# A change to a kernel

A Trainium2 kernel in raw Bass. Each change is traced through the code before it is run; then its result is given, and at the end why.

## The inputs

From the reference program:

~~~python
kernel_name = 'mk_conv_attn_hybrid_d4_conv_nchw512_r4_017889'
~~~

The reference program's inputs, by name, type and shape:

~~~text
x: float32 [8, 128, 16, 16]
L0_conv_Wq: float32 [16, 128]
L0_conv_bq: float32 [16]
L0_conv_Wk: float32 [16, 128]
L0_conv_bk: float32 [16]
L0_conv_Wv: float32 [128, 128]
L0_conv_bv: float32 [128]
L0_conv_gamma: float32 [1]
L0_conv_Wf: float32 [128, 128]
L0_conv_bn_w: float32 [128]
L0_conv_bn_b: float32 [128]
L0_conv_bn_mean: float32 [128]
L0_conv_bn_var: float32 [128]
L1_conv_Wq: float32 [64, 128]
L1_conv_bq: float32 [64]
L1_conv_Wk: float32 [64, 128]
L1_conv_bk: float32 [64]
L1_conv_Wv: float32 [128, 128]
L1_conv_bv: float32 [128]
L1_conv_Ws: float32 [16, 128]
L1_conv_bs: float32 [16]
L1_conv_We: float32 [16, 128]
L1_conv_be: float32 [16]
L2_attn_Wq: float32 [128, 128]
L2_attn_bq: float32 [128]
L2_attn_Wk: float32 [128, 128]
L2_attn_bk: float32 [128]
L2_attn_Wv: float32 [128, 128]
L2_attn_bv: float32 [128]
L2_attn_Wo: float32 [128, 128]
L2_attn_bo: float32 [128]
L2_ffn_gate_w: float32 [128, 8]
L2_ffn_gate_b: float32 [8]
L2_ffn_w1: float32 [8, 128, 512]
L2_ffn_b1: float32 [8, 512]
L2_ffn_w2: float32 [8, 512, 128]
L2_ffn_b2: float32 [8, 128]
L3_attn_Wq: float32 [128, 128]
L3_attn_Wkv: float32 [128, 256]
L3_attn_Wo: float32 [128, 128]
L3_attn_bo: float32 [128]
L3_ffn_router_w: float32 [128, 8]
L3_ffn_w1: float32 [8, 128, 256]
L3_ffn_w2: float32 [8, 256, 128]
L3_ffn_w3: float32 [8, 128, 256]
~~~

## The kernel

This version passes the check below. Parts that the changes do not touch are left out, as marked.

~~~python
from contextlib import ExitStack
import numpy as np
import concourse.bass as bass
from concourse import mybir
F32 = mybir.dt.float32
F32R = mybir.dt.float32r
BF16 = mybir.dt.bfloat16
ALU = mybir.AluOpType
ACT = mybir.ActivationFunctionType
AX = mybir.AxisListType
P = 128
B = 8
N = 256
S = N // P
T = B * N
# ... lines 16 to 18 left out
E = 8
# ... lines 20 to 22 left out
CH = 512
NCH = T // CH
BLK = B * P
FREE_W = 2
FREE_ACC = 2
FREE_H = 3
FREE_Y = NCH + 1
BN_EPS = 1e-5
LN_EPS = 1e-5
PACK = [
# ... lines 33 to 35 left out
    ("Wqkv2", 3 * P), ("Wqk2r", 2 * P), ("Wo2", P), ("gate2", E),
    ("Wq3", 2 * P), ("Wk3", 2 * P), ("Wv3", P), ("Wo3", P), ("router3", E), ("kmask", 1),
    ("bqkv2", 3 * P), ("bqk2r", 2 * P), ("bo2", P), ("gateb2", E),
# ... lines 39 to 46 left out
class Chain:
    def __init__(self, engine, sem):
        self.engine, self.sem, self.base, self.n, self.total = engine, sem, None, 0, 0
    def done(self, ins):
        ins.then_inc(self.sem, 1)
        self.n += 1
        return ins
    def wait(self):
        if self.base is None:
            self.engine.wait_ge(self.sem, self.total + self.n)
        else:
            self.engine.wait_ge(self.sem, self.base + self.n)
# ... lines 59 to 65 left out
def build(nc, a, out):
    ctx = ExitStack()
    with ctx:
        def sb(name, shape, dt=F32):
            return ctx.enter_context(nc.sbuf_tensor(name, shape, dt))
        def sem(name):
            return ctx.enter_context(nc.semaphore(name))
        ps = ctx.enter_context(nc.psum_tensor("ps", [P, 8, CH], F32))
# ... lines 74 to 91 left out
        acc = sb("acc", [P, T])
        gd = nc.dram_tensor("gates_scratch", [2, E, T], F32, kind="Internal").ap()
# ... lines 94 to 98 left out
        s_w, s_w2, s_id = sem("packed_loaded"), sem("rest_loaded"), sem("identb_ready")
        s_set_pe, s_set_v, s_set_p = sem("setup_pe"), sem("setup_dve"), sem("setup_pool")
        s_rot = sem("rotated_ready")
        dve_s, pool_s = sem("dve_steps"), sem("pool_steps")
        xs = own("xs", [P, 2, CH])
# ... lines 104 to 106 left out
        q0 = own("q0", [KD, 2, CH])
        k0 = own("k0", [KD, 2, CH])
# ... lines 109 to 113 left out
        x1 = own("x1", [P, 2, CH])
        pr1 = own("pr1", [P, 2, 4, 272])
        ke1 = own("ke1", [KD, 2, CH])
# ... lines 117 to 123 left out
        names = ("xs0 xs1 qkp qk0 vtp vt0 ep nm ex an atp at0a at0v fp x1 prp pr kep ke z ez vd e1p nm1 ex1 a1 "
                 "a1p aT1 tp tdone").split()
        m = {n: sem("l01_" + n) for n in names}
# ... lines 127 to 137 left out
        def _(sp):
            early = AT["bias1"][1]
            sp.dma_start(w[:, 0:early], a["pack"][:, 0:early]).then_inc(s_w, 16)
            def images_in(p, i):
                sp.dma_start(xs[:, p, :].rearrange("c (b n) -> c b n", b=2),
# ... lines 143 to 145 left out
            sp.dma_start(w[:, early:], a["pack"][:, early:]).then_inc(s_w2, 16)
            for p in range(2):
                sp.wait_ge(m["fp"], p + 1)
                images_in(p, 2 + p)
        @block.gpsimd
        def _(pool):
# ... lines 152 to 154 left out
            chp.done(pool.tensor_scalar(bn_s[:], wc("bn_var"), BN_EPS, None, ALU.add))
# ... lines 156 to 160 left out
            for dst, plain, swapped in ((wb2, "Wqkv2", "Wqk2r"), (bb2, "bqkv2", "bqk2r")):
                for i, (c_, s_) in enumerate((("cosq", "sinq"), ("cosk", "sink"))):
# ... lines 163 to 171 left out
                    chp.done(pool.tensor_tensor(o, o, turned, ALU.add))
# ... lines 173 to 175 left out
            pool.memset(acc[:], 0.0).then_inc(s_rot, 1)
        @block.tensor
        def _(pe):
# ... lines 179 to 243 left out
            with pe.Fori(0, 2) as j:
                in_step((projections, energies, transposes, fused, projections1, keys1, energies1, transposes1, tokens), j)
        @block.scalar
        def _(act):
# ... lines 248 to 252 left out
            def exponentials(p, i):
                act.wait_ge(m["nm"], i + 1)
                for c in range(4):
                    act.activation(A0[:, p, c, :], bank(p, c // 2)[:, (c % 2) * N:(c % 2 + 1) * N], ACT.Exp,
                                   bias=nm0[:, p, c:c + 1], accum_out=sm0[:, p, c:c + 1]).then_inc(m["ex"], 1)
# ... lines 258 to 274 left out
            with act.Fori(0, 2) as j:
                in_step((values, exponentials, copy, norm_relu, gate_exp, keys1, exponentials1), j)
        @block.vector
        def _(dve):
# ... lines 279 to 286 left out
            dve.tensor_scalar(bn_t[:], bn_t[:], bn_s[:], wc("bn_b"), ALU.mult, ALU.add).then_inc(s_set_v, 1)
            def queries_keys(p, i):
                dve.wait_ge(m["qkp"], i + 1)
                dve.tensor_scalar(q0[:, p, :], bank(p, 0)[0:KD], wc("bq0", rows=KD), None, ALU.add).then_inc(m["qk0"], 1)
                dve.tensor_scalar(k0[:, p, :], bank(p, 1)[0:KD], wc("bk0", rows=KD), None, ALU.add).then_inc(m["qk0"], 1)
# ... lines 292 to 295 left out
            def normalise(p, i):
                dve.wait_ge(m["ex"], 4 * i + 4)
# ... lines 298 to 303 left out
            def projected1(p, i):
                dve.wait_ge(m["prp"], i + 1)
                dve.tensor_tensor(pr1[:, p], banks(p, 0, 4)[:, :, 0:272], wc("bias1")[:, None].to_broadcast([P, 4, 272]), ALU.add).then_inc(m["pr"], 1)
# ... lines 307 to 309 left out
                dve.tensor_reduce(g1[:, p, :], qk1[:, p], AX.X, ALU.add).then_inc(m["z"], 1)
            def gate(p, i):
                dve.wait_ge(m["ez"], i + 1)
                chv.done(dve.tensor_scalar(g1[:, p, :], g1[:, p, :], 1.0, None, ALU.add))
# ... lines 314 to 333 left out
            dve.sem_inc(m["tdone"], 2)
            with dve.Fori(0, 2) as j:
# ... lines 336 to 346 left out
        ln = {n: sem("ln_" + n) for n in "var rst nrm".split()}
# ... lines 348 to 357 left out
        def ln_variance(dve, ch, s):
            ch.wait()
            dve.tensor_scalar(var[:, s, :], mv[:, s, :, 1], LN_EPS, None, ALU.add).then_inc(ln["var"], 1)
# ... lines 361 to 368 left out
        def add_bias(pool, n, name, done):
            for s in range(S):
                pool.wait_ge(ln["nrm"], S * n + s + 1)
                ts = t[:, s]
                pool.tensor_tensor(ts, ts, wc(name)[:, None].to_broadcast([P, B, P]), ALU.add).then_inc(done, 1)
# ... lines 374 to 384 left out
        m2 = {n: sem("at2_" + n) for n in "ltp lt qp qkv ep e pn pp pd red pred otp ot op done tbo".split()}
        block2 = room.enter_context(nc.Block())
        OTB2, FB2 = (0, 4), (2, 6)
        POOLS, PES = (1, 3, 4, 6, 7), (0, 2, 5)
# ... lines 389 to 394 left out
        def red_after(s, which, q):
            before = (2 * B - len(PES)) * s + B * which
            return before + len([x for x in range(q + 1) if not (which and x in PES)])
        @block2.gpsimd
        def _(pool):
# ... lines 400 to 414 left out
        def _(act):
# ... lines 416 to 423 left out
        def _(pe):
            for s in range(S):
                ln_transposes(pe, 0, m2["ltp"], s)
            pe.wait_ge(s_rot, 1)
# ... lines 428 to 458 left out
        def _(dve):
            chv.engine = dve
            def projected(s, g):
                dve.wait_ge(m2["qp"], 2 * s + g + 1)
                at = 4 * (1 - g)
                dve.tensor_tensor(qkv[:, s, 4 * g:4 * g + 4, :], ps[:, at:at + 4, 0:3 * P], bb2[:, 4 * g:4 * g + 4, :],
                                  ALU.add).then_inc(m2["qkv"], 1)
# ... lines 466 to 483 left out
                            dve.wait_ge(m2["pred"], len(PES))
                        chv.done(product(dve, s, q, prd[:, 0]))
                        chv.wait()
                        total(s, q, prd[:, 0]).then_inc(m2["red"], 1)
                        own_sums.append(red_after(s, which, q))
            def over_width(s, q, src):
                return dve.tensor_reduce(sc2[:, s, q], src.rearrange("p k (h d) -> p k h d", h=H), AX.X, ALU.add)
            def over_images(s, q, src):
                return dve.tensor_reduce(o2[:, s, q], src.rearrange("p k e -> p e k"), AX.X, ALU.add)
            def centre(s):
                dve.wait_ge(m2["red"], red_after(s, 0, B - 1))
                sc = sc2[:, s]
                chv.done(dve.tensor_reduce(mx2[:, s], sc.rearrange("p q k h -> p q h k"), AX.X, ALU.max))
                chv.wait()
                dve.tensor_tensor(sc, sc, mx2[:, s][:, :, None].to_broadcast([P, B, B, H]), ALU.subtract).then_inc(m2["ep"], 1)
            def normalise(s):
                dve.wait_ge(m2["e"], s + 1)
                chv.done(dve.tensor_reduce(mx2[:, s], sc2[:, s].rearrange("p q k h -> p q h k"), AX.X, ALU.add))
                chv.wait()
                chv.done(dve.reciprocal(mx2[:, s], mx2[:, s]))
                chv.wait()
                dve.tensor_tensor(sc2[:, s], sc2[:, s], mx2[:, s][:, :, None].to_broadcast([P, B, B, H]), ALU.mult).then_inc(m2["pn"], 1)
                dve.wait_ge(m2["pn"], s + 1)
            def add(s):
                dve.wait_ge(m2["op"], s + 1)
                dve.wait_ge(m2["tbo"], s + 1)
                ts = t[:, s]
                dve.tensor_tensor(ts, ts, ps[:, FB2[s]:FB2[s] + 2, :].rearrange("p a (b c) -> p (a b) c", c=P), ALU.add).then_inc(m2["done"], 1)
            for s in range(S):
                ln_moments(dve, chv, [s])
                ln_variance(dve, chv, s)
            for s in range(S):
                ln_apply(dve, 0, s)
            projected(0, 0)
            projected(0, 1)
            dve.wait_ge(m2["qkv"], 2)
            rounds2(0, 0, multiplied, over_width)
            centre(0)
            projected(1, 0)
            projected(1, 1)
            normalise(0)
            rounds2(0, 1, weighted, over_images)
            rounds2(1, 0, multiplied, over_width)
            centre(1)
            add(0)
            normalise(1)
            rounds2(1, 1, weighted, over_images)
            dve.wait_ge(m2["done"], 1)
            ln_moments(dve, chv, [0])
            ln_variance(dve, chv, 0)
            ln_apply(dve, 1, 0)
            add(1)
        gs = {n: sem("gate_" + n) for n in "ltp lt xl lgp ep e g gp gT st".split()}
        def gate_feature_major(xT, s):
            return xT[:].rearrange("p (b s n) -> p b s n", b=B, s=S)[:, :, s, :]
        def experts(layer, w_in, n_up, hid, gate_w, gate_b):
            hc = hid // P
            wcols = (n_up + 1) * hid
            n_bias = hc + 1 if layer == 0 else 0
            room.close()
            R = S * B
            lg = own(f"lg_{layer}", [P, R, E])
            pg = own(f"pg_{layer}", [P, R, E])
            gmx = own(f"gmx_{layer}", [P, R])
            cmp = own(f"cmp_{layer}", [P, R, E, E])
            gT = own(f"gT_{layer}", [E, S, BLK])
            wraw = own(f"wraw_{layer}", [P, 2, wcols + n_bias])
            wH = own(f"wH_{layer}", [P, 2, wcols], F32R)
            wL = own(f"wL_{layer}", [P, 2, wcols], F32R)
            bias = own(f"bias_{layer}", [P, 2, hc + 1])
            G = own(f"G_{layer}", [P, 2, T])
            hraw = own(f"hraw_{layer}", [P, 2, hc, CH])
            hH = own(f"hH_{layer}", [P, 2, hc, CH], F32R)
            hL = own(f"hL_{layer}", [P, 2, hc, CH], F32R)
            yg = own(f"yg_{layer}", [P, 2, CH])
            def rounds(engine):
                for k in range(2 * NCH):
                    yield 0, k, False
                with engine.Fori(1, E // 2 - 1) as j:
                    for k in range(2 * NCH):
# ... lines 564 to 570 stand in the diff
            blk = room.enter_context(nc.Block())
            @blk.sync
            def _(sp):
                def weights(j, p):
                    sp.wait_ge(z["split"], 2 * j + p + 1)
                    sp.dma_start(wraw[:, p, :], w_in[bass.ds(2 * j + p, 1)].rearrange("e p n -> p (e n)")).then_inc(zw[p][0], 16)
                def gates(j, p):
                    e = 2 * j + p
                    sp.wait_ge(z["yg"], NCH * e + 1)
                    for a_half in range(2):
                        c = slice(a_half * T // 2, (a_half + 1) * T // 2)
                        sp.dma_start(G[:, p, c], gd[layer][bass.ds(e, 1), c].to_broadcast([P, T // 2])).then_inc(zw[p][1 + a_half], 16)
                weights(0, 0)
                weights(0, 1)
                for s in range(S):
                    sp.wait_ge(gs["gT"], S * layer + s + 1)
                    sp.dma_start(gd[layer].rearrange("e (b s n) -> e b s n", b=B, s=S)[:, :, s, :],
                                 gT[:, s, :].rearrange("e (b n) -> e b n", b=B)).then_inc(gs["st"], 16)
                sp.wait_ge(gs["st"], 16 * S * (layer + 1))
                gates(0, 0)
                gates(0, 1)
                with sp.Fori(1, E // 2) as j:
                    for p in range(2):
                        weights(j, p)
# ... lines 595 to 601 stand in the diff
            @blk.gpsimd
            def _(pool):
                pool.sem_inc(z["split"], FREE_W)
                chp.engine = pool
                chp.done(pool.memset(cmp[:], 0.0))
                for s in range(S):
                    if layer == 1 or s == 1:
                        ln_pool(pool, nn, s)
                def lower(j, p):
# ... lines 611 to 620 stand in the diff
                if layer == 1:
                    for c in range(NCH):
                        act.wait_ge(fin["tp"], c + 1)
                        act.activation(acc[:, c * CH:(c + 1) * CH], ps[:, 4 + c, :], ACT.Copy).then_inc(fin["done"], 1)
                for s in range(S):
                    act.wait_ge(gs["ltp"], S * layer + s + 1)
                    act.activation(lnT[:, s, :], flat(ps[:, 2 * s:2 * s + 2, :]), ACT.Copy).then_inc(gs["lt"], 1)
                act.wait_ge(gs["ep"], layer + 1)
                act.activation(pg[:], lg[:], ACT.Exp).then_inc(gs["e"], 1)
                act.preload_act_table(ACT.Gelu if layer == 0 else ACT.Silu)
                for j, k, last in rounds(act):
                    item = 2 * NCH * j + k
                    act.wait_ge(z["hl"], 2 * (item - 1) + FREE_H)
                    def high(g):
                        if g == 0:
                            act.wait_ge(z["yp"], item - 1 + FREE_Y)
                        act.wait_ge(z["act"], item * hc + 2 * g + 2)
                        act.activation(hH[:, k % 2, 2 * g:2 * g + 2, :], hraw[:, k % 2, 2 * g:2 * g + 2, :], ACT.Copy).then_inc(z["hH"], 1)
                    for h in range(hc):
                        act.wait_ge(z["hp"], item * hc + h + 1)
                        if layer == 0:
                            act.activation(hraw[:, k % 2, h, :], ps[:, h, :], ACT.Gelu,
                                           bias=bias[:, k // NCH, h:h + 1]).then_inc(z["act"], 1)
                            if h >= 2:
                                high(h - 2)
                        else:
                            act.activation(hraw[:, k % 2, h, :], ps[:, 2 * h, :], ACT.Silu).then_inc(z["act"], 1)
                    if layer == 1:
                        act.wait_ge(z["yp"], item - 1 + FREE_Y)
                        for h in range(hc):
                            act.wait_ge(z["hm"], item * hc + h + 1)
                            act.activation(hH[:, k % 2, h, :], hraw[:, k % 2, h, :], ACT.Copy).then_inc(z["hH"], 1)
                    if isinstance(j, int) and item == 0:
                        for s in range(S):
                            act.wait_ge(gs["gp"], S * layer + s + 1)
                            act.activation(gT[:, s, :].rearrange("p (a b) -> p a b", a=2), ps[0:E, 4 + 2 * s:6 + 2 * s, :], ACT.Copy).then_inc(gs["gT"], 1)
            @blk.tensor
            def _(pe):
                if layer == 1:
                    for c in range(NCH):
                        for i in range(4):
                            x = pe.transpose(ps[:, 4 + c, i * P:(i + 1) * P], t[:, i % 2, 2 * c + i // 2, :], ident)
                        x.then_inc(fin["tp"], 1)
                LGB = 6
                for s in range(S):
                    ln_transposes(pe, nn, gs["ltp"], s)
                    if layer == 1 and s == 0:
                        pe.wait_ge(fin["done"], NCH)
                    if layer == 0 or s == 1:
                        for g in ((s,) if layer == 0 else range(S)):
                            pe.wait_ge(gs["lt"], S * layer + g + 1)
                            for b in range(B):
                                r = g * B + b
                                x = pe.matmul(ps[:, LGB, r * E:(r + 1) * E], lnT[:, g, b * P:(b + 1) * P], wc(gate_w), start=True, stop=True)
                x.then_inc(gs["lgp"], 1)
                def gates_transposed():
                    pe.wait_ge(gs["g"], layer + 1)
                    for s in range(S):
                        for b in range(B):
                            x = pe.transpose(ps[0:E, 4 + 2 * s + b // 4, (b % 4) * P:(b % 4 + 1) * P], lg[:, s * B + b, :], ident)
                        x.then_inc(gs["gp"], 1)
                pe.wait_ge(gs["xl"], S * (layer + 1))
                pe.sem_inc(z["yp"], FREE_Y)
                def up(j, k):
                    item, p = 2 * NCH * j + k, k // NCH % 2
                    xa, xb = xH[:, (k % NCH) * CH:(k % NCH + 1) * CH], xL[:, (k % NCH) * CH:(k % NCH + 1) * CH]
                    if k % NCH == 0:
                        pe.wait_ge(z["split"], 2 * j + k // NCH + 1 + FREE_W)
                    for h in range(hc):
                        if not (isinstance(item, int) and item == 0):
                            pe.wait_ge(z["act"] if layer == 0 else z["hm"], (item - 1) * hc + h + 1)
                        for u in range(n_up):
                            at = u * hid + h * P
                            o = ps[:, n_up * h + u, :]
                            pe.matmul(o, wH[:, p, at:at + P], xa, start=True, stop=False)
                            pe.matmul(o, wH[:, p, at:at + P], xb, start=False, stop=False)
                            x = pe.matmul(o, wL[:, p, at:at + P], xa, start=False, stop=True)
                        x.then_inc(z["hp"], 1)
                def down(j, k):
                    item, p = 2 * NCH * j + k, k // NCH
                    if isinstance(j, int) and item == 0:
                        pe.wait_ge(gs["gT"], S * (layer + 1))
                    pe.wait_ge(z["yg"], item - 1 + FREE_Y)
                    pe.wait_ge(z["hl"], 2 * (item + 1) + FREE_H)
                    for h in range(hc):
                        at = n_up * hid + h * P
                        o = ps[:, 4 + k % 2, :]
                        pe.matmul(o, wH[:, p, at:at + P], hH[:, k % 2, h, :], start=h == 0, stop=False)
                        pe.matmul(o, wH[:, p, at:at + P], hL[:, k % 2, h, :], start=False, stop=False)
# ... lines 710 to 716 stand in the diff
                        x = pe.transpose(ps[:, 6 + c % 2, i * P:(i + 1) * P], acc[:, c * CH + i * P:c * CH + (i + 1) * P], ident)
                    x.then_inc(fin["tp"], 1)
                up(0, 0)
                gates_transposed()
                for j, k, last in rounds(pe):
                    if not (last and k == 2 * NCH - 1):
                        up(j, k + 1)
                    down(j, k)
                    if layer == 0 and last and k >= NCH + 2:
                        sums_transposed(k - NCH - 2)
                if layer == 0:
                    sums_transposed(NCH - 2)
                    sums_transposed(NCH - 1)
            @blk.vector
            def _(dve):
                chv.engine = dve
                half = hc // 2
                def upper(j, p):
# ... lines 735 to 746 stand in the diff
                    ln_variance(dve, chv, s)
                for s in halves:
                    ln_apply(dve, nn, s)
                upper(0, 0)
                for s in range(S):
                    dve.wait_ge(gs["lt"], S * layer + s + 1)
                    lnv = lnT[:, s, :].rearrange("p (b n) -> p b n", b=B)
                    chv.done(dve.tensor_copy(gate_feature_major(xH, s), lnv))
                    chv.wait()
                    dve.tensor_tensor(gate_feature_major(xL, s), lnv, gate_feature_major(xH, s).bitcast(F32), ALU.subtract).then_inc(gs["xl"], 1)
                dve.wait_ge(gs["lgp"], layer + 1)
                lgb = ps[:, 6, 0:R * E].rearrange("p (r e) -> p r e", r=R)
                if gate_b is None:
                    chv.done(dve.tensor_copy(lg[:], lgb))
                else:
                    chv.done(dve.tensor_tensor(lg[:], lgb, wc(gate_b)[:, None].to_broadcast([P, R, E]), ALU.add))
                chv.wait()
                chv.done(dve.tensor_reduce(gmx[:], lg[:], AX.X, ALU.max))
                chv.wait()
                dve.tensor_tensor(lg[:], lg[:], gmx[:, :, None].to_broadcast([P, R, E]), ALU.subtract).then_inc(gs["ep"], 1)
                dve.wait_ge(gs["e"], layer + 1)
                chv.done(dve.tensor_reduce(gmx[:], pg[:], AX.X, ALU.add))
                chv.wait()
                chv.done(dve.reciprocal(gmx[:], gmx[:]))
                chv.wait()
                chv.done(dve.tensor_tensor(pg[:], pg[:], gmx[:, :, None].to_broadcast([P, R, E]), ALU.mult))
                chv.wait()
                for i in range(E):
                    def expert_i(n):
                        return pg[:, :, i:i + 1].to_broadcast([P, R, n])
                    if i > 0:
                        k = dve.tensor_tensor(cmp[:, :, i, 0:i], pg[:, :, 0:i], expert_i(i), ALU.is_ge)
                    if i + 1 < E:
                        k = dve.tensor_tensor(cmp[:, :, i, i + 1:E], pg[:, :, i + 1:E], expert_i(E - 1 - i), ALU.is_gt)
                chv.done(k)
                chv.wait()
                chv.done(dve.tensor_reduce(lg[:], cmp[:], AX.X, ALU.add))
                chv.wait()
                k = dve.scalar_tensor_tensor(lg[:], lg[:], TOPK - 0.5, pg[:], ALU.is_lt, ALU.mult)
                if layer == 0:
                    k.then_inc(gs["g"], 1)
                else:
                    chv.done(k)
                    chv.wait()
                    chv.done(dve.tensor_reduce(gmx[:], lg[:], AX.X, ALU.add))
                    chv.wait()
                    chv.done(dve.reciprocal(gmx[:], gmx[:]))
                    chv.wait()
                    dve.tensor_tensor(lg[:], lg[:], gmx[:, :, None].to_broadcast([P, R, E]), ALU.mult).then_inc(gs["g"], 1)
                def add_sums(c):
                    dve.wait_ge(fin["tp"], c + 1)
                    tc = t[:, :, 2 * c:2 * c + 2, :].rearrange("p s b c -> p b s c")
                    dve.tensor_tensor(tc, tc, ps[:, 6 + c % 2, :].rearrange("p (b s c) -> p b s c", b=2, s=2), ALU.add).then_inc(fin["done"], 1)
                def moments_of_sums(c):
                    dve.wait_ge(fin["done"], c + 1)
                    ln_moments(dve, chv, range(S), (2 * c, 2 * c + 1))
                def gated(j, k):
                    item, p, c = 2 * NCH * j + k, k // NCH, k % NCH
# ... lines 805 to 828 stand in the diff
                        for h in range(hc):
                            dve.wait_ge(z["act"], item * hc + h + 1)
                            dve.tensor_tensor(hraw[:, k % 2, h, :], hraw[:, k % 2, h, :], ps[:, 2 * h + 1, :], ALU.mult).then_inc(z["hm"], 1)
                    if layer == 1:
                        before(gated, j, k)
                    for g in range(2):
                        src, hi = hraw[:, k % 2, g * half:(g + 1) * half, :], hH[:, k % 2, g * half:(g + 1) * half, :]
                        dve.wait_ge(z["hH"], 2 * item + g + 1)
# ... lines 837 to 843 stand in the diff
                        upper(j + 1, 0)
                    if layer == 0 and last and k == 2 * NCH - 1:
# ... lines 846 to 852 stand in the diff
                        moments_of_sums(c)
                    for s in range(S):
                        ln_variance(dve, chv, s)
        experts(0, a["ex2"], 1, F2, "gate2", "gateb2")
        room.close()
        wq3H, wq3L = own("wq3H", [P, 2 * P], F32R), own("wq3L", [P, 2 * P], F32R)
        wk3H, wk3L = own("wk3H", [P, 2 * P], F32R), own("wk3L", [P, 2 * P], F32R)
        wv3H, wv3L = own("wv3H", [P, P], F32R), own("wv3L", [P, P], F32R)
        wo3 = own("wo3", [P, 3, P], BF16)
        wtmp = own("wtmp", [P, P])
        q3H, q3L = own("q3H", [P, 2, N], F32R), own("q3L", [P, 2, N], F32R)
        k3H, k3S = own("k3H", [P, 2, N], F32R), own("k3S", [P, 2, N], F32R)
        v3r = own("v3r", [P, 2, S, P])
        vp3 = own("vp3", [P, B, S, H, 3, DH], BF16)
        mx3 = own("mx3", [P, H // 2, 2 * S])
        sm3 = own("sm3", [P, H // 2, 2 * S])
        smb3 = own("smb3", [P, H // 2, 2 * S], BF16)
        s3 = own("s3", [P, 2, 2 * S, N], BF16)
        p3 = own("p3", [P, 2, 2 * S, N], BF16)
        pT3 = own("pT3", [P, 2, 2, S, N], BF16)
        o3b = own("o3b", [P, S, P], BF16)
        oT3 = own("oT3", [P, N], BF16)
        m3 = {n: sem("at3_" + n) for n in
              "wh wl wr wo ltp lt xl vp vb vr v2 v prj pru prl sp sb sub ex p tp pt op o otp ot fp done tbo".split()}
        block4 = room.enter_context(nc.Block())
        QKB, TB, SB, OB = 0, 1, 2, 6
        def images(engine, step, around=None):
            for g in range(4):
                step(0, g, True)
            with engine.Fori(1, B - 2) as b:
                if around:
                    around(b)
                for g in range(4):
                    step(b, g, False)
            if around:
                around(None)
            for b in (B - 2, B - 1):
                for g in range(4):
                    step(b, g, False)
        def there(b, g):
            return not isinstance(b, int) or b < B
        def fragment(b, g, n):
            return b + (g + n) // 4, (g + n) % 4 // 2, (g + n) % 2
        def ahead(b, g, n):
            return (b, g + n) if g + n < 4 else (b + 1, g + n - 4)
        def by_head(x):
            return x.rearrange("p s (h d) -> p s h d", h=H)
        @block4.gpsimd
        def _(pool):
            for s in range(S):
                ln_pool(pool, 2, s)
            for i, (name, wh, wl) in enumerate((("Wq3", wq3H, wq3L), ("Wk3", wk3H, wk3L), ("Wv3", wv3H, wv3L))):
                pool.wait_ge(m3["wh"], i + 1)
                pool.tensor_tensor(wl[:], wc(name), wh[:].bitcast(F32), ALU.subtract).then_inc(m3["wl"], 1)
            pool.wait_ge(m3["wh"], 4)
            pool.tensor_tensor(wtmp[:], wc("Wo3"), wo3[:, 0], ALU.subtract).then_inc(m3["wr"], 1)
            pool.wait_ge(m3["wr"], 1)
            pool.wait_ge(m3["wh"], 5)
            pool.tensor_tensor(wo3[:, 2], wtmp[:], wo3[:, 1], ALU.subtract).then_inc(m3["wo"], 1)
            add_bias(pool, 2, "bo3", m3["tbo"])
            for b in range(B):
                pool.wait_ge(m3["v2"], b + 1)
                pool.tensor_tensor(vp3[:, b, :, :, 2, :], by_head(v3r[:, b % 2]), vp3[:, b, :, :, 1, :], ALU.subtract).then_inc(m3["v"], 1)
        @block4.scalar
        def _(act):
            act.preload_act_table(ACT.Exp)
            for name, wh in (("Wq3", wq3H[:]), ("Wk3", wk3H[:]), ("Wv3", wv3H[:]), ("Wo3", wo3[:, 0])):
                act.activation(wh, wc(name), ACT.Copy).then_inc(m3["wh"], 1)
            ln_copies(act, 2, m3["ltp"], m3["lt"])
            act.wait_ge(m3["wr"], 1)
            act.activation(wo3[:, 1], wtmp[:], ACT.Copy).then_inc(m3["wh"], 1)
            def upper(b, g, part, bank=QKB):
                act.wait_ge(m3["prj"], 4 * b + 2 * g + part + 1)
                dst, scale = ((q3H, DH ** -0.5), (k3H, 1.0))[part]
                act.activation(dst[:, g, :], ps[:, bank, part * N:(part + 1) * N], ACT.Copy, scale=scale).then_inc(m3["pru"], 1)
            def rounded(b, g):
                i = 4 * b + g
                act.wait_ge(m3["sp"], i + 1)
                if not (isinstance(b, int) and i < 2):
                    act.wait_ge(m3["ex"], 4 * (i - 1))
                act.activation(s3[:, g % 2], ps[:, SB + 2 * (g % 2):SB + 2 * (g % 2) + 2, :].rearrange("p a (s n) -> p (a s) n", s=2), ACT.Copy).then_inc(m3["sb"], 1)
            def exponentials(b, g):
                i = 4 * b + g
                act.wait_ge(m3["sub"], 4 * i + 4)
                if not (isinstance(b, int) and i < 2):
                    act.wait_ge(m3["tp"], i - 1)
                for r in range(4):
                    act.activation(p3[:, g % 2, r, :], s3[:, g % 2, r, :], ACT.Exp, accum_out=sm3[:, g, r:r + 1]).then_inc(m3["ex"], 1)
            def evacuate(b, g):
                i = 4 * b + g
                act.wait_ge(m3["tp"], i + 1)
                if not (isinstance(b, int) and i < 2):
# ... lines 945 to 968 left out
        def _(pe):
# ... lines 970 to 974 left out
            def project(b, g, part, bank=QKB):
                n = 4 * b + 2 * g + part
                if not (isinstance(b, int) and n < 4):
# ... lines 978 to 984 left out
            def scores(b, g):
# ... lines 986 to 988 left out
                if not (isinstance(b, int) and i < 2):
# ... lines 990 to 996 left out
                x.then_inc(m3["sp"], 1)
            def transposed(b, g):
                i = 4 * b + g
                pe.wait_ge(m3["p"], 4 * i + 4)
                if not (isinstance(b, int) and i == 0):
                    pe.wait_ge(m3["pt"], i)
                if g in (1, 2) and not (isinstance(b, int) and b == 0):
# ... lines 1004 to 1010 left out
            def values(b, g):
                i = 4 * b + g
                pe.wait_ge(m3["pt"], i + 1)
                if g == 0 and not (isinstance(b, int) and b == 0):
# ... lines 1015 to 1069 left out
        def _(dve):
# ... lines 1071 to 1079 left out
            def lower(b, g, part, bank=QKB):
                dve.wait_ge(m3["pru"], 4 * b + 2 * g + part + 1)
                src = ps[:, bank, part * N:(part + 1) * N]
                if part == 0:
                    x = dve.scalar_tensor_tensor(q3L[:, g, :], src, DH ** -0.5, q3H[:, g, :].bitcast(F32), ALU.mult, ALU.subtract)
                else:
                    x = dve.scalar_tensor_tensor(k3S[:, g, :], k3H[:, g, :].bitcast(F32), wc("kmask"), src, ALU.mult, ALU.add)
                x.then_inc(m3["prl"], 1)
# ... lines 1088 to 1093 left out
            def normalise(b, g):
                dve.wait_ge(m3["ex"], 4 * (4 * b + g) + 4)
# ... lines 1096 to 1101 left out
            def gather(b):
                dve.wait_ge(m3["op"], 4 * b + 4)
                if not isinstance(b, int) or b > 0:
                    dve.wait_ge(m3["otp"], b)
                with nc.allow_low_precision(reason="the reference's output here is bfloat16; the sum itself is float32"):
                    dve.tensor_reduce(by_head(o3b[:]), ps[:, OB:OB + 2, 0:384].rearrange("p s (h a d) -> p s h d a", h=H, a=3),
                                      AX.X, ALU.add).then_inc(m3["o"], 1)
            def copy_out(b):
                dve.wait_ge(m3["otp"], b + 1)
                if not isinstance(b, int) or b > 0:
                    dve.wait_ge(m3["fp"], b)
                dve.tensor_copy(oT3[:], psb(TB)[:, 0:N]).then_inc(m3["ot"], 1)
            def add(b):
                dve.wait_ge(m3["fp"], b + 1)
                tb = t[:, :, bass.ds(b, 1), :].rearrange("p s b c -> p s (b c)")
                dve.tensor_tensor(tb, tb, ps[:, TB, 0:N].rearrange("p (s c) -> p s c", s=S), ALU.add).then_inc(m3["done"], 1)
# ... lines 1118 to 1125 left out
            for n in range(4):
                lower(*fragment(0, 0, n), bank=n)
# ... lines 1128 to 1130 left out
            lower(*fragment(0, 0, 4))
            def step(b, g, first):
# ... lines 1133 to 1135 left out
                if there(*fragment(b, g, 5)[:2]):
                    lower(*fragment(b, g, 5))
# ... lines 1138 to 1141 left out
                if g == 2 and not first:
                    add(b - 1)
# ... lines 1144 to 1152 left out
            add(B - 1)
        experts(1, a["ex3"], 2, F3, "router3", None)
        room.close()
def _layout(inp):
# ... lines 1157 to 1188 left out
    pack = np.concatenate([np.asarray(parts[n], np.float32) for n, _ in PACK], 1)
    def down(x, hid):
        return x.reshape(E, hid // P, P, P).transpose(0, 2, 1, 3).reshape(E, P, hid)
    ex2 = np.concatenate([inp["L2_ffn_w1"], down(inp["L2_ffn_w2"], F2), inp["L2_ffn_b1"].reshape(E, F2 // P, P).transpose(0, 2, 1),
# ... lines 1193 to 1205 left out
~~~

## The check

Each version is built for the chip and then run in the instruction-level simulator with its race detector on. The run must end, and the outputs must be finite and agree with the reference within bounds. A version can fail by a data race, a semaphore race, a deadlock, NaN or inf, wrong values, a read of memory that it has not written, or a refusal by the build. The simulator fills memory that was never written with NaN and refuses most reads of bytes that still belong to an earlier tile. The race detector takes semaphore waits and drains, with what follows from them, as order. Queue order serves between TensorE's matmuls and transposes, except in the row-tile case below; on another engine it does not order a compute instruction's write after an earlier compute instruction's read, whatever the distance. It also counts as data races, when nothing orders them, two engines on one PSUM bank and 32-partition quadrant, reads included; two matmuls from different row tiles of one tiling mode into one bank and quadrant; and two Pool instructions in which different Q7 cores both read or both write the same 16 partitions, the cores being counted from each operand's start partition. A wait on an engine's compute instruction covers its earlier compute instructions. Most reads of SBUF or PSUM bytes last written under another tensor's name are refused, padding included.

## Change 1, to the kernel above

~~~diff
--- before.py
+++ after.py
@@ -564,7 +564,7 @@
                         yield j, k, False
                 for k in range(2 * NCH):
                     yield E // 2 - 1, k, True
-            z = {n: sem(f"ex{layer}_" + n) for n in "split wH hp act hm hH hl yp yg acc".split()}
+            z = {n: sem(f"ex{layer}_" + n) for n in "split wH hp act hm hH hl yp yg acc0 acc1".split()}
             zw = [[sem(f"ex{layer}_{n}{p}") for n in ("w", "ga", "gb")] for p in range(2)]
             fin = {n: sem(f"fin{layer}_" + n) for n in "tp done st".split()}
             nn = 1 + 2 * layer
@@ -595,7 +595,7 @@
                         gates(j, p)
                 if layer == 1:
                     for c in range(NCH):
-                        sp.wait_ge(z["acc"], (E - 1) * NCH + c + 1 + FREE_ACC)
+                        sp.wait_ge(z[f"acc{c % 2}"], 16 * (((E - 1) * NCH + c) // 2) + 16)
                         sp.dma_start(out.rearrange("b c n -> c b n")[:, 2 * c:2 * c + 2, :],
                                      acc[:, c * CH:(c + 1) * CH].rearrange("c (b n) -> c b n", b=2)).then_inc(fin["st"], 16)
                     sp.wait_ge(fin["st"], 16 * NCH)
@@ -611,10 +611,16 @@
                     pool.wait_ge(z["wH"], 2 * j + p + 1)
                     pool.tensor_tensor(wL[:, p, 0:wcols], wraw[:, p, 0:wcols], wH[:, p, 0:wcols].bitcast(F32), ALU.subtract).then_inc(z["split"], 1)
                 lower(0, 0)
-                with pool.Fori(0, E // 2 - 1) as j:
-                    lower(j, 1)
-                    lower(j + 1, 0)
-                lower(E // 2 - 1, 1)
+                pool.wait_ge(s_rot if layer == 0 else fin["done"], 1 if layer == 0 else NCH)
+                for e in range(E):
+                    for c in range(NCH):
+                        item = NCH * e + c
+                        pool.wait_ge(z["yg"], item + 1 + FREE_Y)
+                        if item >= 2:
+                            pool.wait_ge(z[f"acc{c % 2}"], 16 * (item // 2))
+                        pool.dma_start(acc[:, c * CH:(c + 1) * CH], yg[:, c % 2, :], accum_op=ALU.add).then_inc(z[f"acc{c % 2}"], 16)
+                        if c == 1 and e + 1 < E:
+                            lower((e + 1) // 2, (e + 1) % 2)
             @blk.scalar
             def _(act):
                 act.preload_act_table(ACT.Exp)
@@ -710,7 +716,7 @@
                         x = pe.matmul(o, wL[:, p, at:at + P], hH[:, k % 2, h, :], start=False, stop=h == hc - 1)
                     x.then_inc(z["yp"], 1)
                 def sums_transposed(c):
-                    pe.wait_ge(z["acc"], (E - 1) * NCH + c + 1 + FREE_ACC)
+                    pe.wait_ge(z[f"acc{c % 2}"], 16 * (((E - 1) * NCH + c) // 2) + 16)
                     if c >= 2:
                         pe.wait_ge(fin["done"], c - 1)
                     for i in range(4):
@@ -735,12 +741,12 @@
                     dve.wait_ge(zw[p][0], 16 * (j + 1))
                     if not isinstance(j, int) or j > 0:
                         dve.wait_ge(z["yp"], NCH * (2 * j + p - 1) + FREE_Y)
+                        dve.wait_ge(z["yg"], NCH * (2 * j + p - 1) + FREE_Y)
                     if layer == 0:
                         dve.tensor_copy(bias[:, p, :], wraw[:, p, wcols:])
                     dve.tensor_copy(wH[:, p, 0:wcols], wraw[:, p, 0:wcols]).then_inc(z["wH"], 1)
                 dve.sem_inc(z["hl"], FREE_H)
                 dve.sem_inc(z["yg"], FREE_Y)
-                dve.sem_inc(z["acc"], FREE_ACC)
                 halves = (0, 1) if layer == 1 else (1,)
                 for s in halves:
                     ln_moments(dve, chv, [s])
@@ -805,24 +811,19 @@
                     dve.wait_ge(z["yp"], item + 1 + FREE_Y)
                     if c % 2 == 0:
                         dve.wait_ge(zw[p][1 + c // 2], 16 * (j + 1))
-                    dve.wait_ge(z["acc"], item - 1 + FREE_ACC)
+                    if not (isinstance(j, int) and item < 2):
+                        dve.wait_ge(z[f"acc{k % 2}"], 16 * NCH * j + 16 * (k // 2))
                     gsl = G[:, p, c * CH:(c + 1) * CH]
                     if layer == 0:
                         dve.scalar_tensor_tensor(yg[:, k % 2, :], ps[:, 4 + k % 2, :], bias[:, p, hc:hc + 1],
                                                  gsl, ALU.add, ALU.mult).then_inc(z["yg"], 1)
                     else:
                         dve.tensor_tensor(yg[:, k % 2, :], ps[:, 4 + k % 2, :], gsl, ALU.mult).then_inc(z["yg"], 1)
-                def added(j, k):
-                    item, c = 2 * NCH * j + k, k % NCH
-                    ac = acc[:, c * CH:(c + 1) * CH]
-                    dve.wait_ge(z["yg"], item + 1 + FREE_Y)
-                    dve.tensor_tensor(ac, ac, yg[:, k % 2, :], ALU.add).then_inc(z["acc"], 1)
                 def before(step, j, k):
                     if k > 0:
                         step(j, k - 1)
                     elif not (isinstance(j, int) and j == 0):
                         step(j - 1, 2 * NCH - 1)
-                dve.wait_ge(s_rot if layer == 0 else fin["done"], 1 if layer == 0 else NCH)
                 for j, k, last in rounds(dve):
                     item = 2 * NCH * j + k
                     if layer == 1:
@@ -837,7 +838,6 @@
                         dve.tensor_tensor(hL[:, k % 2, g * half:(g + 1) * half, :], src, hi.bitcast(F32), ALU.subtract).then_inc(z["hl"], 1)
                     if layer == 0:
                         before(gated, j, k)
-                    before(added, j, k)
                     if k == 1:
                         upper(j, 1)
                     if k == NCH + 1 and not last:
@@ -846,7 +846,6 @@
                         add_sums(0)
                         moments_of_sums(0)
                 gated(E // 2 - 1, 2 * NCH - 1)
-                added(E // 2 - 1, 2 * NCH - 1)
                 if layer == 0:
                     for c in range(1, NCH):
                         add_sums(c)
~~~

### Trace

1. The hunks in order:
 - Semaphore list: `acc` becomes `acc0 acc1`, one more semaphore per layer.
 - SP, layer 1: the wait before the output DMA of `acc` chunk c.
 - Pool: the `Fori` of `lower` becomes an unrolled loop of 32 accumulating DMAs from `yg[:, c % 2]` into `acc`, with `lower` in between.
 - PE: `sums_transposed` waits on the new semaphores.
 - DVE `upper`: adds a wait on `z["yg"]`. The `sem_inc` of `acc` goes.
 - DVE `gated`: the wait before writing `yg[:, k % 2]`.
 - DVE: `added` and its calls go, and so does the wait on `s_rot` / `fin["done"]`.

2. Names and counts. T = 8*256 = 2048 and NCH = 4, so there are 32 items per layer. Every printed use of `z["acc"]` is replaced. Summing the printed semaphore lists gives about 137, against the 256 on the core, of which some are reserved, so two more fit. Chunk parity c % 2 equals item parity and k % 2, because NCH is even. Producer and waiters therefore name the same semaphore.

3. Is the DMA legal? `pool.dma_start(acc[:, c*CH:(c+1)*CH], yg[:, c % 2, :], accum_op=ALU.add)` is issued from GpSimd. The Trainium skill's DMA page ties accumulation during a DMA to SWDGE. Both sides are [128, 512] F32 in SBUF with no cast, and both access patterns are contiguous within a partition. No element is named twice. PSUM is not involved. Legal.

4. Who writes `acc` first? In layer 0 it is `pool.memset(acc[:], 0.0).then_inc(s_rot, 1)`, and Pool now waits for `s_rot` at 1. In layer 1 it is the four ScalarE copies incrementing `fin["done"]`, and Pool waits for NCH = 4. Those are the only increments of `fin["done"]` in layer 1. The copies depend on PE transposes issued at the block's start, before anything that needs Pool. `lower(0, 0)` also precedes the wait. No cycle here.

5. Are two accumulates to one chunk ordered? The skill's DMA page warns that an accumulate beside another access of the same bytes loses writes unless the earlier semaphore is awaited.
 - Items 0 and 1 take chunks 0 and 1.
 - Item 2 waits `acc0 >= 16`, item 3 waits `acc1 >= 16`.
 - Item 4 (chunk 0 again) waits `acc0 >= 32`, so items 0 and 2 have both landed.
 - Item 17 waits `acc1 >= 128`: items 1, 3, ..., 15 are eight DMAs.
 - Item 31 waits `acc1 >= 240`: fifteen DMAs.

 Each semaphore has at most one DMA in flight, so the hazard of two DMAs filling one count does not arise.

6. Does the DMA read a finished `yg`? Pool waits `z["yg"] >= item + 1 + FREE_Y`. FREE_Y = 5, so item 0 needs 6: the 5 of `sem_inc` plus the increment of `gated(0, 0)`. Item 31 needs 37 = 5 + 32. Exact.

7. Is `yg` overwritten while the DMA reads it? `gated` for item 2 waits `acc0 >= 64*0 + 16*1 = 16`, so DMA 0 is complete. Item 8 (j = 1, k = 0) waits 64: items 0, 2, 4, 6 give 64. A call `step(j - 1, 7)` at j = 2 concerns item 15 and waits `acc1 >= 64 + 48 = 112`: items 1 to 13 odd are seven DMAs, 112. Item 31 waits 192 + 48 = 240, fifteen DMAs. The item's own DMA cannot run before `gated` finishes, so no later increment can meet the wait. Skipping the wait for items 0 and 1 is right, since both slots are fresh. The DMA wait also orders the write after DVE's own earlier write to that slot.

8. Final readers. PE and SP wait `16*((28 + c)//2) + 16`: c = 0 and 1 give 240, c = 2 and 3 give 256. Item 28 is the fifteenth DMA on `acc0`, 240. Could item 30's partial increments fill 240 early? Pool issues item 30 only after its own wait for `acc0 >= 240`. Item 31 stands likewise behind 29. All four final DMAs are awaited by PE in layer 0 and SP in layer 1, so none outlives its block.

9. Moving `lower` behind the DMAs: can it starve PE? `lower(0, 1)` follows item 1's DMA, which needs `gated(0, 1)`, run in DVE's k = 2 round. PE first needs it in `up(0, 4)`, called at k = 3, with `split >= 4` (2 + two lowers). Before that PE has issued `up(2)`, `down(1)`, `up(3)` and `down(2)`, all that DVE's k = 2 round and `gated` of item 1 need. ScalarE's waits for item 2 are on yp of item 0 and hp of item 2, both available. `lower(1, 0)` follows item 5, gated at k = 6. PE needs it at k = 7 in `up(j, 8)`, with `split >= 5`. The last, `lower(3, 1)`, follows item 25, gated at k = 2 of j = 3, and is needed at k = 3. The `wH` it waits for comes from `upper(3, 1)` at k = 1, earlier. In layer 1 `gated` stands before the hL work but after `hm`, which again needs only `up(2)`. No cycle.

10. `lower` is still called once per expert: e = 0 to 6 give (0,1), (1,0), ..., (3,1), plus (0,0). `weights(1, 0)` waits `split >= 3`, met by `lower(0, 0)`, which does not depend on the DMAs. Its data feed `upper(1, 0)` at k = 5.

11. Waits lost with `added`. It had awaited `gated`'s completion on DVE, which orders the `bias[:, p]` overwrite in `upper` after `gated`'s read. The added wait replaces it: `upper(1, 0)` waits `yg >= 9`, items 0 to 3, while `gated` of item 4 has already been issued at k = 5. `upper(j, 1)` waits 8j + 5, items to 8j - 1, the last gated at k = 0, before k = 1. Neither can block. `bias` written then read on DVE is ordered through `wH`, Pool's `split`, PE and `yp`. `G` refills wait `yg >= 4e + 1`, which is expert e-2 fully gated.

12. The removed DVE wait on `s_rot` / `fin["done"]` guarded `acc`, which DVE no longer touches. In layer 1 the ScalarE reads of banks 4 to 7 are ordered before PE's later writes by `pe.wait_ge(fin["done"], NCH)`, and DVE reads those banks only after PE's increments.

13. Layer 0 tail. PE's `sums_transposed(0)` at k = 6 needs item 28, gated at DVE's k = 5. DVE's `add_sums(0)` at k = 7 needs that transpose only. `gated` of item 31 follows, then Pool's DMA releases `acc1` at 256 for chunk 3, while chunk 2 needs item 30, gated at k = 7. `sums_transposed(2)` also needs `fin["done"] >= 1`, from `add_sums(0)`. No cycle. The additions per chunk keep expert order in fp32, so the values hold.

14. Weighing. No fault was found. The riskiest new access is the unordered-by-nature accumulate into `acc` while `yg` slots are recycled. `pool.wait_ge(z[f"acc{c % 2}"], 16 * (item // 2))` closes the first, and the matching wait in `gated` closes the second. What remains is builder behaviour for an SBUF-to-SBUF accumulating DMA, on which nothing points to a refusal. The forecast is a pass.

Verdict before the run: it passes the check (chance of passing: 85 in 100).

### Result

The version passed the check.

## Why change 1 passed

A near version failed with a data race:

~~~text
RaceCondition: Single-core race (core 0)
WRITE(bias_0) without proper synchronization with prior op READ(bias_0) which is DVE instruction #270, but this WRITE is only synchronized with DVE instructions through #269.
[cut]
~~~

From that version to this one:

~~~diff
--- before.py
+++ after.py
@@ -742,4 +742,5 @@
                     if not isinstance(j, int) or j > 0:
                         dve.wait_ge(z["yp"], NCH * (2 * j + p - 1) + FREE_Y)
+                        dve.wait_ge(z["yg"], NCH * (2 * j + p - 1) + FREE_Y)
                     if layer == 0:
                         dve.tensor_copy(bias[:, p, :], wraw[:, p, wcols:])
~~~

The place most likely to break was the reuse of `bias[:, p, :]` in layer 0. Before the change, `added` waited on `z["yg"]` for `item + 1 + FREE_Y`. That covered the `bias[:, p, hc:hc + 1]` read in `gated` before `upper` overwrote it. Removing `added` removed that cover.

For `upper(1, 0)` the `yp` wait is 4 + 5 = 9, which proves only that PE finished items 0 to 3. `gated` reads `bias` after that. By k = 5 the other printed waits reach item 2 only: `acc0 >= 32` covers the DMAs of items 0 and 2, and PE's `down` of item 4 waited `yg >= 8`. Item 3's read stays open.

The near version lacked only the `yg` wait, and its message names a write of `bias_0` against DVE read #270, synchronized through #269. The pair is likely item 3's `gated` and the `tensor_copy` into `bias` in `upper(1, 0)`. The added `yg >= 9` is 5 plus four increments, so it covers item 3.

The deciding rule is the check's stated one: outside TensorE, queue order does not order a compute instruction's write after an earlier compute instruction's read. The new DMAs to one chunk are kept apart by Pool's wait on the semaphore of their chunk parity; a wait for the earlier DMA's semaphore is what the Trainium skill's DMA page requires for accumulates.

The trace in hindsight. The forecast was right. Step 11 decided it: it found that `added` had ordered the `bias` overwrite, and that `upper(1, 0)` now waits `yg >= 9`, items 0 to 3. Steps 5 to 8 close the accumulate and `yg` slot risks, and recounting gives the same 64, 112, 128, 240 and 256. Step 9's list of ScalarE's waits for item 2 leaves out `z["hl"] >= 5`, which item 0's hL work meets. Step 14 names the `acc` accumulate as the riskiest access, while the near version broke at `bias`, which step 11 had closed. The result settles the doubt about the build accepting an SBUF-to-SBUF accumulating DMA; behaviour on a chip is not run. The lines with the waits of steps 9 and 13 are printed, in the kernel or in the diff; the bodies of helpers such as `ln_moments` are left out.

To carry over. When an engine's step is moved to a DMA queue, list what its removed waits also ordered on that engine, here a `yg` wait that protected a later overwrite of `bias`, and check that a remaining or new wait reaches the last reader.
